# A change to a kernel

A Trainium2 kernel in Tile. Each change is traced through the code before it is run; then its result is given, and at the end why.

## The inputs

From the reference program:

~~~python
kernel_name = 'mk_adj_resnorm_d2_adj_256_572df4'
def setup_inputs(seed: int = 0):
    np.random.seed(seed)
    _w = jnp.asarray
    def _rec_inputs():
        import jax
        import jax.numpy as jnp
        _gk = jax.random.key(seed)
        x = -0.0002928 + 1 * jax.random.normal(jax.random.fold_in(_gk, 1), (16, 1024, 256), jnp.float32)
        _a = jax.random.bernoulli(jax.random.fold_in(_gk, 2), 0.015625, (1024, 1024))
        _a = jnp.logical_or(_a, jnp.swapaxes(_a, -1, -2))
        _a = jnp.logical_or(_a, jnp.eye(1024, dtype=bool))
        _af = _a.astype(jnp.float32)
        _af = _af * jax.random.uniform(jax.random.fold_in(_gk, 3), (1024, 1024), jnp.float32, 0.05, 5.06092)
        adj = _af
        return x, adj
    x, adj = _rec_inputs()
    def _L0_gnn_setup():
        import jax, jax.numpy as jnp
        import numpy as np
        HEADS = 4
        key = jax.random.key(seed)
        k1, k2, k3 = jax.random.split(key, 3)
        B, N, C = (16, 1024, 256)
        x = jax.random.normal(k1, (B, N, C), dtype=jnp.float32)
        para = jnp.ones((1, C, 32, 32), dtype=jnp.float32)
        adj = jax.random.normal(k2, (N, N), dtype=jnp.float32)
        kv_w = jax.random.normal(k3, (C, 2 * C), dtype=jnp.float32) * 0.02
        return {'x': x, 'para': para, 'adj': adj, 'kv_w': kv_w}
    _L0_gnn_all = _L0_gnn_setup()
    _L0_gnn_in = {k: v for k, v in _L0_gnn_all.items() if k in ('para', 'kv_w', )}
    del _L0_gnn_all
    def _L1_gnn_setup():
        import jax, jax.numpy as jnp
        import numpy as np
        N = 6890
        B = 32
        IN_DIM = 256
        HID_DIM = 128
        def _make_adj(key):
            a = jax.random.uniform(key, (N, N), dtype=jnp.float32)
            a = (a < 0.001).astype(jnp.float32)
            a = jnp.maximum(a, a.T)
            deg = jnp.sum(a, axis=1, keepdims=True)
            return a / jnp.maximum(deg, 1.0)
        def _graph_conv(x, adj, w_loop, w_neigh, b):
            loop = jnp.einsum('bnd,dh->bnh', x, w_loop)
            neigh = jnp.einsum('nm,bmh->bnh', adj, jnp.einsum('bnd,dh->bnh', x, w_neigh))
            return loop + neigh + b
        key = jax.random.key(seed)
        k = jax.random.split(key, 8)
        s1 = 1.0 / np.sqrt(IN_DIM)
        s2 = 1.0 / np.sqrt(HID_DIM)
        return {'x': jax.random.normal(k[0], (B, N, IN_DIM), dtype=jnp.float32), 'adj': _make_adj(k[1]), 'w1_loop': jax.random.normal(k[2], (IN_DIM, HID_DIM), dtype=jnp.float32) * s1, 'w1_neigh': jax.random.normal(k[3], (IN_DIM, HID_DIM), dtype=jnp.float32) * s1, 'b1': jnp.zeros((HID_DIM,), dtype=jnp.float32), 'w2_loop': jax.random.normal(k[4], (HID_DIM, IN_DIM), dtype=jnp.float32) * s2, 'w2_neigh': jax.random.normal(k[5], (HID_DIM, IN_DIM), dtype=jnp.float32) * s2, 'b2': jnp.zeros((IN_DIM,), dtype=jnp.float32)}
    _L1_gnn_all = _L1_gnn_setup()
    _L1_gnn_in = {k: v for k, v in _L1_gnn_all.items() if k in ('w1_loop', 'w1_neigh', 'b1', 'w2_loop', 'w2_neigh', 'b2', )}
    del _L1_gnn_all
    return {
        "x": x,
        "adj": adj,
        "L0_gnn_para": _L0_gnn_in["para"],
        "L0_gnn_kv_w": _L0_gnn_in["kv_w"],
        "L1_gnn_w1_loop": _L1_gnn_in["w1_loop"],
        "L1_gnn_w1_neigh": _L1_gnn_in["w1_neigh"],
        "L1_gnn_b1": _L1_gnn_in["b1"],
        "L1_gnn_w2_loop": _L1_gnn_in["w2_loop"],
        "L1_gnn_w2_neigh": _L1_gnn_in["w2_neigh"],
        "L1_gnn_b2": _L1_gnn_in["b2"],
    }
~~~

## The kernel

This version passes the check below.

~~~python
import math
from contextlib import ExitStack
import concourse.bass as bass
import concourse.tile as tile
from concourse import mybir
from concourse.bass import ts
from concourse.masks import make_identity
from concourse._compat import with_exitstack
F32 = mybir.dt.float32
I32 = mybir.dt.int32
AF = mybir.ActivationFunctionType
ALU = mybir.AluOpType
AX = mybir.AxisListType
@with_exitstack
def kernel_body(
    ctx: ExitStack,
    tc: tile.TileContext,
    x: bass.AP,
    adj: bass.AP,
    para: bass.AP,
    kv_w: bass.AP,
    w1_loop: bass.AP,
    w1_neigh: bass.AP,
    b1: bass.AP,
    w2_loop: bass.AP,
    w2_neigh: bass.AP,
    b2: bass.AP,
    out: bass.AP,
):
    nc = tc.nc
    B, N, C = x.shape
    P = 128
    NT = N // P
    NC = C // P
    HEADS = 4
    HD = C // HEADS
    HID = w1_loop.shape[1]
    FB = 512
    NJ = N // FB
    TJ = FB // P
    EPS = 1e-5
    EPS2 = EPS / 2.25
    QSCALE = (1.0 + 1e-06) / (math.sqrt(HD) + 1e-06)
    DEN_MIN = 1e-25
    DEN_MAX = 1e28
    ROWS = 15
    S = 32
    NB = N // S
    UNITS = [(pair, j) for pair in range(NC) for j in range(NJ)]
    Q = P // S
    const = ctx.enter_context(tc.tile_pool(name="const", bufs=1))
    xpool = ctx.enter_context(tc.tile_pool(name="xpool", bufs=2))
    work = ctx.enter_context(tc.tile_pool(name="work", bufs=1))
    small = ctx.enter_context(tc.tile_pool(name="small", bufs=4))
    psum = ctx.enter_context(tc.tile_pool(name="psum", bufs=2, space=bass.MemoryType.PSUM))
    def big_psum(name):
        return psum.tile([P, N], F32, tag="big", name=name, bufs=3)
    def bank_psum(name):
        return psum.tile([P, FB], F32, tag="bank", name=name, bufs=2)
    def load_x(b, name):
        xb = xpool.tile([P, NT, C], F32, tag="x", name=f"x_{name}")
        nc.sync.dma_start(out=xb, in_=x[b].rearrange("(t p) c -> p t c", p=P))
        return xb
    def row_tile(name):
        return work.tile([P, N], F32, tag="row", name=name, bufs=ROWS)
    def load_blocked(b, name):
        tiles = []
        for cc in range(NC):
            t = row_tile(f"xB_{name}_{cc}")
            for a in range(Q):
                c0 = cc * P + a * S
                nc.sync.dma_start(
                    out=t[a * S:(a + 1) * S, :].rearrange("k (bn r) -> k bn r", r=S),
                    in_=x[b, :, c0:c0 + S].rearrange("(bn k) r -> k bn r", k=S))
            tiles.append(t)
        return tiles
    x_first = load_x(0, "0")
    kvw_sb = const.tile([P, NC, 2 * C], F32, name="kvw_sb")
    nc.scalar.dma_start(out=kvw_sb, in_=kv_w.rearrange("(cc p) f -> p cc f", p=P))
    adj_sb = const.tile([P, NT, N], F32, name="adj_sb")
    para_sb = const.tile([P, NC, N], F32, name="para_sb")
    w1l_sb = const.tile([P, NC, HID], F32, name="w1l_sb")
    w1n_sb = const.tile([P, NC, HID], F32, name="w1n_sb")
    w2l_sb = const.tile([HID, C], F32, name="w2l_sb")
    w2n_sb = const.tile([HID, C], F32, name="w2n_sb")
    b1_sb = const.tile([HID, 1], F32, name="b1_sb")
    b2_sb = const.tile([P, C], F32, name="b2_sb")
    def load_adj():
        for t in range(NT):
            nc.sync.dma_start(out=adj_sb[:, t, :], in_=adj[t * P:(t + 1) * P, :])
        nc.sync.dma_start(out=para_sb, in_=para.rearrange("o (cc p) a b -> p (o cc) (a b)", p=P))
    def load_weights():
        nc.sync.dma_start(out=w1l_sb, in_=w1_loop.rearrange("(cc p) f -> p cc f", p=P))
        nc.sync.dma_start(out=w1n_sb, in_=w1_neigh.rearrange("(cc p) f -> p cc f", p=P))
        nc.sync.dma_start(out=w2l_sb, in_=w2_loop)
        nc.sync.dma_start(out=w2n_sb, in_=w2_neigh)
        nc.sync.dma_start(out=b1_sb, in_=b1.rearrange("(p o) -> p o", o=1))
        nc.sync.dma_start(out=b2_sb, in_=b2.rearrange("(o f) -> o f", o=1).to_broadcast([P, C]))
        for w in (w2l_sb, w2n_sb, b2_sb):
            nc.gpsimd.tensor_scalar_mul(w, w, 1.0 / 3.0)
    ident = const.tile([P, P], F32, name="ident")
    make_identity(nc, ident)
    neg_half = const.tile([P, NB], F32, name="neg_half")
    nc.gpsimd.memset(neg_half, -0.5)
    ones_sb = const.tile([P, 1], F32, name="ones_sb")
    nc.gpsimd.memset(ones_sb, 1.0)
    fold = const.tile([P, Q, S], F32, name="fold")
    nc.vector.tensor_reduce(fold[:, 0, :], ident.rearrange("p (i k) -> p k i", k=S), AX.X, ALU.add)
    for a in range(1, Q):
        nc.vector.tensor_copy(fold[:, a, :], fold[:, 0, :])
    quarter = const.tile([P, Q], F32, name="quarter")
    nc.vector.tensor_reduce(quarter, ident.rearrange("p (i k) -> p i k", k=S), AX.X, ALU.add)
    den_min = const.tile([P, N // S], F32, name="den_min")
    nc.gpsimd.memset(den_min, 1.0)
    den_max = const.tile([P, N // S], F32, name="den_max")
    nc.gpsimd.memset(den_max, 1.0)
    adjT_sb = const.tile([P, NT, N], F32, name="adjT_sb")
    def adj_blocked(mt):
        t = row_tile(f"adjB_{mt}")
        for a in range(Q):
            nc.sync.dma_start(
                out=t[a * S:(a + 1) * S, :].rearrange("k (bn r) -> k bn r", r=S),
                in_=adj[:, mt * P + a * S:mt * P + (a + 1) * S].rearrange("(bn k) r -> k bn r", k=S))
        return t
    def channel_major(blocked, name):
        dst = work.tile([P, NC, N], F32, tag="xT", name=name, bufs=2)
        for cc in range(NC):
            nc.vector.transpose(dst[:, cc, :], blocked[cc])
        return dst
    def prepare_first(xb):
        xT = work.tile([P, NC, N], F32, tag="xT", name="xT_0", bufs=2)
        c_col = small.tile([P, NT], F32, tag="c_col", name="c_col_0", bufs=2)
        for cc in range(NC):
            pt = big_psum(f"xT_ps_{cc}")
            for t in range(NT):
                nc.tensor.transpose(pt[:, ts(t, P)], xb[:, t, ts(cc, P)], ident)
            for j in range(NJ):
                (nc.vector.tensor_copy if j else nc.scalar.copy)(xT[:, cc, ts(j, FB)], pt[:, ts(j, FB)])
        nc.vector.tensor_reduce(c_col, xb, AX.X, ALU.add)
        nc.vector.tensor_scalar_mul(c_col, c_col, 1.0 / C)
        return xT, c_col
    def first_row(c_col):
        pc = big_psum("mean_ps")
        for t in range(NT):
            nc.tensor.transpose(pc[:, ts(t, P)], c_col[:, t:t + 1].to_broadcast([P, P]), ident)
        c_row = work.tile([P, N], F32, tag="c_row", name="c_row_0")
        nc.scalar.copy(c_row, pc)
        return c_row
    def prepare(blocked, name):
        xT = channel_major(blocked, f"xT_{name}")
        part = small.tile([P, NC, NB], F32, tag="part", name=f"part_{name}", bufs=2)
        for cc in range(NC):
            nc.vector.tensor_reduce(part[:, cc, :], blocked[cc].rearrange("p (bn r) -> p bn r", r=S), AX.X, ALU.add)
        return xT, part
    def fold_sums(part, name):
        pm = bank_psum(f"{name}_ps")
        for cc in range(NC):
            nc.tensor.matmul(pm[:, 0:NB], fold.rearrange("p a k -> p (a k)"), part[:, cc, :],
                             start=(cc == 0), stop=(cc == NC - 1))
        return pm[:, 0:NB]
    def means(part, name):
        mean = small.tile([P, NB], F32, tag="mean", name=f"mean_{name}", bufs=2)
        nc.vector.tensor_scalar_mul(mean, fold_sums(part, f"mean_{name}"), 1.0 / C)
        c_row = work.tile([P, N], F32, tag="c_row", name=f"c_row_{name}")
        nc.vector.transpose(c_row.rearrange("p (bn k) -> p bn k", k=S), mean.unsqueeze(2).to_broadcast([P, NB, S]))
        own = small.tile([P, NT, Q], F32, tag="own", name=f"own_{name}", bufs=1)
        nc.vector.tensor_mul(own, mean.rearrange("p (t i) -> p t i", i=Q),
                             quarter.unsqueeze(1).to_broadcast([P, NT, Q]))
        c_col = small.tile([P, NT], F32, tag="c_col", name=f"c_col_{name}", bufs=2)
        nc.vector.tensor_reduce(c_col, own, AX.X, ALU.add)
        return c_row, c_col
    def statistics(mv, xb, ts_, name):
        for t in ts_:
            st = small.tile([P, nc.vector.BN_STATS_DIM], F32, tag="st", name=f"st_{name}_{t}")
            nc.vector.bn_stats(st, xb[:, t, :])
            nc.vector.bn_aggr(mv[:, t, :], st)
    def reciprocal_deviation(mv, name, eps):
        rstd = small.tile([P, NT], F32, tag="rstd", name=f"rstd_{name}", bufs=2)
        nc.vector.tensor_scalar_add(rstd, mv[:, :, 1], eps)
        nc.gpsimd.tensor_tensor(rstd, rstd, neg_half[:, 0:NT], ALU.pow)
        return rstd
    def normalize(mv, rstd, xb):
        for t in range(NT):
            nc.vector.tensor_scalar(xb[:, t, :], xb[:, t, :], mv[:, t, 0:1], rstd[:, t:t + 1],
                                    op0=ALU.subtract, op1=ALU.mult)
    def layernorm(xb, name):
        mv = small.tile([P, NT, 2], F32, tag="mv", name=f"mv_{name}", bufs=2)
        statistics(mv, xb, range(NT), name)
        normalize(mv, reciprocal_deviation(mv, name, EPS), xb)
    def by_node(t):
        return t.rearrange("p (bn r) -> p bn r", r=S)
    class BlockedNorm:
        def __init__(self, xB, sums, name):
            self.xB, self.sums, self.name = xB, sums, name
        def mean(self):
            mean = small.tile([P, NB], F32, tag="mean", name=f"mean1_{self.name}", bufs=2)
            nc.vector.tensor_scalar_mul(mean, fold_sums(self.sums, f"sum1_{self.name}"), 1.0 / C)
            for cc in range(NC):
                x_cc = by_node(self.xB[cc])
                nc.vector.tensor_sub(x_cc, x_cc, mean.unsqueeze(2).to_broadcast([P, NB, S]))
        def squares(self):
            self.part = small.tile([P, NC, NB], F32, tag="part", name=f"sq_part_{self.name}", bufs=2)
            for cc in range(NC):
                sq = row_tile(f"sq_{self.name}_{cc}")
                nc.scalar.activation(sq, self.xB[cc], AF.Square)
                nc.vector.tensor_reduce(self.part[:, cc, :], by_node(sq), AX.X, ALU.add)
        def variance(self):
            self.rstd = small.tile([P, NB], F32, tag="rstd1", name=f"rstd1_{self.name}", bufs=2)
            nc.vector.tensor_scalar(self.rstd, fold_sums(self.part, f"sum2_{self.name}"), 1.0 / C, EPS,
                                    op0=ALU.mult, op1=ALU.add)
            nc.gpsimd.tensor_tensor(self.rstd, self.rstd, neg_half, ALU.pow)
        def scale(self):
            for cc in range(NC):
                x_cc = by_node(self.xB[cc])
                nc.vector.tensor_mul(x_cc, x_cc, self.rstd.unsqueeze(2).to_broadcast([P, NB, S]))
        def spread(self):
            self.x1T = channel_major(self.xB, f"x1T_{self.name}")
            self.x1 = xpool.tile([P, NT, C], F32, tag="x", name=f"x1_{self.name}")
            for cc in range(NC):
                src = self.xB[cc].rearrange("p (t i r) -> p t i r", i=Q, r=S)
                for i in range(Q):
                    for a in range(Q):
                        c0 = cc * P + a * S
                        nc.sync.dma_start(out=self.x1[i * S:(i + 1) * S, :, c0:c0 + S],
                                          in_=src[a * S:(a + 1) * S, :, i, :])
    def keys(b, xT, between=lambda: None):
        kT = work.tile([P, NC, N], F32, tag="kT", name=f"kT_{b}")
        for kb in range(NC):
            if kb == 1:
                between()
            pk = big_psum(f"k_ps_{b}_{kb}")
            for j in range(NJ):
                for cc in range(NC):
                    nc.tensor.matmul(pk[:, ts(j, FB)], kvw_sb[:, cc, ts(kb, P)], xT[:, cc, ts(j, FB)],
                                     start=(cc == 0), stop=(cc == NC - 1))
            nc.scalar.copy(kT[:, kb, :], pk)
        return kT
    def values(b, xT, copy=nc.scalar.copy):
        v = work.tile([P, NT, C], F32, tag="v", name=f"v_{b}")
        per = FB // C
        for g in range(NT // per):
            pv = bank_psum(f"v_ps_{b}_{g}")
            for i in range(per):
                for cc in range(NC):
                    nc.tensor.matmul(pv[:, ts(i, C)], xT[:, cc, ts(g * per + i, P)], kvw_sb[:, cc, C:2 * C],
                                     start=(cc == 0), stop=(cc == NC - 1))
            copy(v[:, g * per:(g + 1) * per, :], pv.rearrange("p (i c) -> p i c", c=C))
        return v
    class Queries:
        def __init__(self, b, xb, c_row, c_col):
            self.b, self.xb, self.c_row, self.c_col = b, xb, c_row, c_col
            self.wg = {}
            self.pg = None
        def weigh(self, t):
            self.likeness(t)
            self.times_adj(t)
        def likeness(self, t):
            wg = row_tile(f"wg_{self.b}_{t}")
            nc.scalar.activation(wg, self.c_row, AF.Abs, bias=self.c_col[:, t:t + 1], scale=-1.0)
            nc.scalar.activation(wg, wg, AF.Tanh, scale=-0.5)
            self.wg[t] = wg
        def times_adj(self, t):
            wg = self.wg[t]
            nc.vector.scalar_tensor_tensor(wg, wg, 1.0, adj_sb[:, t, :], op0=ALU.add, op1=ALU.mult)
        def step(self, t):
            if t == 0:
                self.pg = [big_psum(f"g_ps_{self.b}_{cb}") for cb in range(NC)]
            wg = self.wg.pop(t)
            for cb in range(NC):
                for j in range(NJ):
                    nc.tensor.matmul(self.pg[cb][:, ts(j, FB)], self.xb[:, t, ts(cb, P)], wg[:, ts(j, FB)],
                                     start=(t == 0), stop=(t == NT - 1))
        def end(self):
            qT = work.tile([P, NC, N], F32, tag="qT", name=f"qT_{self.b}")
            for cb in range(NC):
                nc.vector.tensor_mul(qT[:, cb, :], self.pg[cb], para_sb[:, cb, :])
                nc.scalar.activation(qT[:, cb, :], qT[:, cb, :], AF.Relu, scale=QSCALE)
            return qT
    class Attention:
        def __init__(self, b, xB, qT, kT, v):
            self.b, self.xB, self.qT, self.kT, self.v = b, xB, qT, kT, v
            self.sums = small.tile([P, NC, NB], F32, tag="sums", name=f"sums_{b}", bufs=2)
        def scores(self, u):
            b, (pair, j) = self.b, UNITS[u]
            self.pr = []
            for mt in range(NT):
                ps = big_psum(f"s_{b}_{u}_{mt}")
                for s in range(2):
                    rows = slice(s * HD, (s + 1) * HD)
                    nc.tensor.matmul(ps[:, ts(s, FB)], self.kT[rows, pair, ts(mt, P)], self.qT[rows, pair, ts(j, FB)],
                                     start=True, stop=True)
                pr = row_tile(f"pr_{b}_{u}_{mt}")
                nc.scalar.activation(pr, ps, AF.Exp)
                self.pr.append(pr)
                if mt == 1:
                    acc = row_tile(f"acc_{b}_{u}")
                    nc.vector.tensor_add(acc, self.pr[0], pr)
                elif mt > 1:
                    nc.vector.tensor_add(acc, acc, pr)
            accB = row_tile(f"accB_{b}_{u}")
            nc.vector.transpose(accB, acc)
            self.part = small.tile([P, N // S], F32, tag="den_part", name=f"den_part_{b}_{u}", bufs=2)
            nc.vector.tensor_reduce(self.part, by_node(accB), AX.X, ALU.add)
        def outputs(self, u):
            b, (pair, j) = self.b, UNITS[u]
            pav = bank_psum(f"av_{b}_{u}")
            for mt in range(NT):
                for s in range(2):
                    nc.tensor.matmul(pav[s * HD:(s + 1) * HD, :],
                                     self.v[:, mt, pair * P + s * HD:pair * P + (s + 1) * HD],
                                     self.pr[mt][:, ts(s, FB)], start=(mt == 0), stop=(mt == NT - 1))
            self.o = work.tile([P, FB], F32, tag="o", name=f"o_{b}_{u}")
            nc.vector.transpose(self.o, pav)
        def add(self, u):
            b, (pair, j) = self.b, UNITS[u]
            half = FB // S
            pd = bank_psum(f"den_ps_{b}_{u}")
            den = pd[:, 0:2 * half]
            nc.tensor.matmul(den, fold.rearrange("p a k -> p (a k)"), self.part, start=True, stop=True)
            rden = small.tile([P, half], F32, tag="rden", name=f"rden_{b}_{u}", bufs=2)
            for s in range(2):
                rows = slice(s * HD, (s + 1) * HD)
                nc.vector.reciprocal(rden[rows, :], den[rows, ts(s, half)])
            nc.vector.tensor_tensor(den_min, den_min, den, ALU.min)
            nc.vector.tensor_tensor(den_max, den_max, den, ALU.max)
            o = by_node(self.o)
            nc.vector.tensor_mul(o, o, rden.unsqueeze(2).to_broadcast([P, half, S]))
            dst = by_node(self.xB[pair][:, ts(j, FB)])
            nc.vector.tensor_add(dst, dst, o)
            nc.vector.tensor_reduce(self.sums[:, pair, ts(j, half)], dst, AX.X, ALU.add)
    def safe_attention(b, xb, qT, kT, v):
        for pair in range(NC):
            for j in range(NJ):
                pav = bank_psum(f"zav_{b}_{pair}_{j}")
                den = small.tile([P, TJ, 2], F32, tag="den", name=f"zden_{b}_{pair}_{j}", bufs=2)
                for s in range(2):
                    rows = slice(s * HD, (s + 1) * HD)
                    probs = []
                    for i in range(TJ):
                        t = j * TJ + i
                        ps = big_psum(f"zs_{b}_{pair}_{t}_{s}")
                        for mj in range(NJ):
                            nc.tensor.matmul(ps[:, ts(mj, FB)], qT[rows, pair, ts(t, P)],
                                             kT[rows, pair, ts(mj, FB)], start=True, stop=True)
                        nmax = small.tile([P, 1], F32, tag="nmax", name=f"znmax_{b}_{pair}_{t}_{s}")
                        nc.vector.tensor_reduce(nmax, ps, AX.X, ALU.max, negate=True)
                        pr = row_tile(f"zpr_{b}_{pair}_{t}_{s}")
                        nc.scalar.activation(pr, ps, AF.Exp, bias=nmax, accum_out=den[:, i, s:s + 1])
                        probs.append(pr)
                    for mt in range(NT):
                        pt = big_psum(f"zpT_ps_{b}_{pair}_{j}_{s}_{mt}")
                        for i in range(TJ):
                            nc.tensor.transpose(pt[:, ts(i, P)], probs[i][:, ts(mt, P)], ident)
                        pT = work.tile([P, FB], F32, tag="row", name=f"zpT_{b}_{pair}_{j}_{s}_{mt}", bufs=ROWS)
                        nc.vector.tensor_copy(pT, pt[:, 0:FB])
                        nc.tensor.matmul(pav[rows, :], v[:, mt, pair * P + s * HD:pair * P + (s + 1) * HD], pT,
                                         start=(mt == 0), stop=(mt == NT - 1))
                oT = row_tile(f"zoT_{b}_{pair}_{j}")[:, 0:FB]
                nc.scalar.copy(oT, pav)
                rden = small.tile([P, TJ, 2], F32, tag="zrden", name=f"zrden_{b}_{pair}_{j}", bufs=2)
                nc.vector.reciprocal(rden, den)
                po = bank_psum(f"zo_ps_{b}_{pair}_{j}")
                for i in range(TJ):
                    nc.tensor.transpose(po[:, ts(i, P)], oT[:, ts(i, P)], ident)
                for i in range(TJ):
                    t = j * TJ + i
                    for s in range(2):
                        cols = slice(pair * P + s * HD, pair * P + (s + 1) * HD)
                        nc.vector.scalar_tensor_tensor(
                            xb[:, t, cols], po[:, i * P + s * HD:i * P + (s + 1) * HD], rden[:, i, s:s + 1],
                            xb[:, t, cols], op0=ALU.mult, op1=ALU.add)
    def blocked_of(xb, name):
        tiles = []
        for cc in range(NC):
            t = row_tile(f"x1B_{name}_{cc}")
            dst = t.rearrange("p (t i r) -> p t i r", i=Q, r=S)
            for i in range(Q):
                for a in range(Q):
                    c0 = cc * P + a * S
                    nc.sync.dma_start(out=dst[a * S:(a + 1) * S, :, i, :], in_=xb[i * S:(i + 1) * S, :, c0:c0 + S])
            tiles.append(t)
        return tiles
    class GraphConv:
        def __init__(self, b, x, xT):
            self.b, self.x, self.xT = b, x, xT
        def first(self, halfway=None):
            b, xT = self.b, self.xT
            p1 = big_psum(f"t1_ps_{b}")
            for t in range(NT):
                for cc in range(NC):
                    nc.tensor.matmul(p1[:, ts(t, HID)], xT[:, cc, ts(t, P)], w1n_sb[:, cc, :],
                                     start=(cc == 0), stop=(cc == NC - 1))
            t1 = row_tile(f"t1_{b}").rearrange("p (t f) -> p t f", f=HID)
            nc.scalar.copy(t1, p1.rearrange("p (t f) -> p t f", f=HID))
            self.h1T = row_tile(f"h1T_{b}")
            self.h1 = row_tile(f"h1_{b}")
            for j in range(NJ):
                if j and halfway:
                    halfway()
                ph = bank_psum(f"h1_ps_{b}_{j}")
                for cc in range(NC):
                    nc.tensor.matmul(ph, w1l_sb[:, cc, :], xT[:, cc, ts(j, FB)], start=(cc == 0), stop=False)
                for mt in range(NT):
                    nc.tensor.matmul(ph, t1[:, mt, :], adjT_sb[:, mt, ts(j, FB)], start=False, stop=(mt == NT - 1))
                nc.scalar.activation(self.h1T[:, ts(j, FB)], ph, AF.Relu, bias=b1_sb)
            self.turn(0)
        def turn(self, j):
            pt = bank_psum(f"h1n_ps_{self.b}_{j}")
            for i in range(TJ):
                nc.tensor.transpose(pt[:, ts(i, P)], self.h1T[:, ts(j * TJ + i, P)], ident)
            nc.scalar.copy(self.h1[:, ts(j, FB)], pt)
        def second(self):
            self.turn(1)
            for j in range(NJ):
                self.neighbours(j)
        def neighbours(self, j):
            if j == 0:
                self.uT = row_tile(f"uT_{self.b}")
            pu = bank_psum(f"u_ps_{self.b}_{j}")
            for mt in range(NT):
                nc.tensor.matmul(pu, self.h1[:, ts(mt, P)], adjT_sb[:, mt, ts(j, FB)],
                                 start=(mt == 0), stop=(mt == NT - 1))
            nc.scalar.copy(self.uT[:, ts(j, FB)], pu)
        def last(self):
            b, x = self.b, self.x
            per = N // C
            for g in range(NT // per):
                p2 = big_psum(f"h2_ps_{b}_{g}")
                for i in range(per):
                    t = g * per + i
                    nc.tensor.matmul(p2[:, ts(i, C)], self.uT[:, ts(t, P)], w2n_sb, start=True, stop=False)
                    nc.tensor.matmul(p2[:, ts(i, C)], self.h1T[:, ts(t, P)], w2l_sb, start=False, stop=True)
                z = row_tile(f"z_{b}_{g}").rearrange("p (i c) -> p i c", c=C)
                nc.vector.tensor_add(z, p2.rearrange("p (i c) -> p i c", c=C),
                                     b2_sb.unsqueeze(1).to_broadcast([P, per, C]))
                rows = slice(g * per, (g + 1) * per)
                nc.vector.scalar_tensor_tensor(x[:, rows, :], z, 0.0, x[:, rows, :], op0=ALU.max, op1=ALU.add)
        def moments(self):
            self.mv = small.tile([P, NT, 2], F32, tag="mv", name=f"mv_{self.b}", bufs=2)
            statistics(self.mv, self.x, range(NT), f"g{self.b}")
            self.rstd = reciprocal_deviation(self.mv, f"g{self.b}", EPS2)
        def finish(self, dst):
            normalize(self.mv, self.rstd, self.x)
            nc.sync.dma_start(out=dst.rearrange("(t p) c -> p t c", p=P), in_=self.x)
    def run():
        xT, c_col = prepare_first(x_first)
        load_adj()
        xB = load_blocked(0, "a0")
        load_weights()
        start = {}
        def first_weights():
            start["q"] = Queries(0, x_first, first_row(c_col), c_col)
            start["q"].weigh(0)
        kT = keys(0, xT, first_weights)
        q = start["q"]
        for t in (1, 2):
            q.likeness(t)
        v = values(0, xT, nc.vector.tensor_copy)
        for t in (1, 2):
            q.times_adj(t)
        for t in range(NT):
            if t + 3 < NT:
                q.weigh(t + 3)
            q.step(t)
        qT = q.end()
        conv = None
        for b in range(B):
            more = b + 1 < B
            att = Attention(b, xB, qT, kT, v)
            if more:
                xb = load_x(b + 1, str(b + 1))
            ready = {}
            def first():
                if conv:
                    conv.first()
                ready["xT"], ready["part"] = prepare(load_blocked(b + 1, str(b + 1)), str(b + 1))
            def second():
                if conv:
                    conv.second()
            def last():
                if conv:
                    conv.last()
            between = [first, second, last] if more else [None, None, None]
            for u in range(len(UNITS)):
                if b == 0:
                    tiles = [adj_blocked(mt) for mt in range(2 * u, 2 * u + 2)]
                att.scores(u)
                att.outputs(u)
                if u == 2 and more:
                    q = Queries(b + 1, xb, *ready["mean"])
                    for t in range(3):
                        q.weigh(t)
                if u < 3 and between[u] is not None:
                    between[u]()
                if u < 3:
                    att.add(u)
                if u == 1 and more:
                    ready["mean"] = means(ready["part"], str(b + 1))
                if b == 0:
                    for k, mt in enumerate(range(2 * u, 2 * u + 2)):
                        nc.vector.transpose(adjT_sb[:, mt, :], tiles[k])
            norm = BlockedNorm(xB, att.sums, str(b))
            if more:
                xT = ready["xT"]
                for t in range(3, NT):
                    q.likeness(t)
                q.times_adj(3)
                q.step(0)
                att.add(3)
                q.times_adj(4)
                if conv:
                    conv.moments()
                q.step(1)
                q.times_adj(5)
                q.step(2)
                q.step(3)
                norm.mean()
                q.times_adj(6)
                q.times_adj(7)
                q.step(4)
                norm.squares()
                q.step(5)
                q.step(6)
                norm.variance()
                if conv:
                    conv.finish(out[b - 1])
                xB = load_blocked(b + 1, f"a{b + 1}")
                q.step(7)
                qT = q.end()
                norm.scale()
                norm.spread()
                kT, v = keys(b + 1, xT), values(b + 1, xT)
            else:
                conv.first(lambda: att.add(3))
                norm.mean()
                norm.squares()
                conv.turn(1)
                conv.neighbours(0)
                norm.variance()
                conv.neighbours(1)
                conv.last()
                norm.scale()
                norm.spread()
                conv.moments()
                conv.finish(out[b - 1])
            conv = GraphConv(b, norm.x1, norm.x1T)
        conv.first()
        conv.second()
        conv.last()
        conv.moments()
        conv.finish(out[B - 1])
    with tc.manual_schedule():
        run()
    good = small.tile([P, 2], F32, tag="good", name="good", bufs=1)
    ext = small.tile([P, 2], F32, tag="ext", name="ext", bufs=1)
    nc.vector.tensor_reduce(ext[:, 0:1], den_min, AX.X, ALU.min)
    nc.vector.tensor_reduce(ext[:, 1:2], den_max, AX.X, ALU.max)
    nc.vector.tensor_single_scalar(good[:, 0:1], ext[:, 0:1], DEN_MIN, op=ALU.is_ge)
    nc.vector.tensor_single_scalar(good[:, 1:2], ext[:, 1:2], DEN_MAX, op=ALU.is_le)
    nc.vector.tensor_mul(good[:, 0:1], good[:, 0:1], good[:, 1:2])
    pn = bank_psum("good_ps")
    nc.tensor.matmul(pn[0:1, 0:1], good[:, 0:1], ones_sb, start=True, stop=True)
    n_good = small.tile([1, 1], I32, tag="n_good", name="n_good", bufs=1)
    nc.vector.tensor_copy(n_good, pn[0:1, 0:1])
    count = nc.values_load(n_good[0:1, 0:1])
    with tc.If(count < P):
        with tc.For_i(0, B, 1) as b:
            xb = load_x(b, "z")
            xT, part = prepare(load_blocked(b, "z"), "z")
            q = Queries("z", xb, *means(part, "z"))
            kT, v = keys("z", xT), values("z", xT)
            for t in range(NT):
                q.weigh(t)
                q.step(t)
            safe_attention("z", xb, q.end(), kT, v)
            layernorm(xb, "za")
            conv = GraphConv("z", xb, channel_major(blocked_of(xb, "z"), "x1T_z"))
            conv.first()
            conv.second()
            conv.last()
            conv.moments()
            conv.finish(out[b])
_INS = ['x', 'adj', 'L0_gnn_para', 'L0_gnn_kv_w', 'L1_gnn_w1_loop', 'L1_gnn_w1_neigh', 'L1_gnn_b1',
        'L1_gnn_w2_loop', 'L1_gnn_w2_neigh', 'L1_gnn_b2']
_OUTS = [((16, 1024, 256), 'float32')]
def kernel(**inputs):
    import numpy as _np
    import concourse.bacc as _bacc
    import concourse.tile as _tile
    from concourse import mybir as _mybir
    from concourse.bass_utils import run_bass_kernel_spmd as _run
    nc = _bacc.Bacc("TRN2", target_bir_lowering=False, num_devices=1)
    arrays, args = {}, []
    for name in _INS:
        a = _np.ascontiguousarray(inputs[name])
        arrays[f"in_{name}_dram"] = a
        args.append(nc.dram_tensor(f"in_{name}_dram", a.shape, _mybir.dt.from_np(a.dtype), kind="ExternalInput").ap())
    for i, (shape, dtype) in enumerate(_OUTS):
        dt = _mybir.dt.from_np(_np.dtype(dtype))
        args.append(nc.dram_tensor(f"out_{i}_dram", shape, dt, kind="ExternalOutput").ap())
    with _tile.TileContext(nc) as tc:
        kernel_body(tc, *args)
    r = _run(nc, [arrays], core_ids=[0])
    got = tuple(r.results[0][f"out_{i}_dram"] for i in range(len(_OUTS)))
    return got[0]
~~~

## The check

Each version is built for the chip and then run in the instruction-level simulator with its race detector on. The run must end, and the outputs must be finite and agree with the reference within bounds. A version can fail by a data race, a semaphore race, a deadlock, NaN or inf, wrong values, a read of memory that it has not written, or a refusal by the build. The simulator fills memory that was never written with NaN and refuses most reads of bytes that still belong to an earlier tile. Tile gives a tile its slot at its first write; tiles of one tag take their slots in the order in which the code first writes them, while other ready work may be reordered; a deadlock over slots is found when the kernel is built. The race detector takes semaphore waits and drains, with what follows from them, as order. Queue order serves between TensorE's matmuls and transposes, except in the row-tile case below; on another engine it does not order a compute instruction's write after an earlier compute instruction's read, whatever the distance. It also counts as data races, when nothing orders them, two engines on one PSUM bank and 32-partition quadrant, reads included; two matmuls from different row tiles of one tiling mode into one bank and quadrant; and two Pool instructions in which different Q7 cores both read or both write the same 16 partitions, the cores being counted from each operand's start partition. A wait on an engine's compute instruction covers its earlier compute instructions. Most reads of SBUF or PSUM bytes last written under another tensor's name are refused, padding included.

## Change 1, to the kernel above

~~~diff
--- before.py
+++ after.py
@@ -55,6 +55,8 @@
     psum = ctx.enter_context(tc.tile_pool(name="psum", bufs=2, space=bass.MemoryType.PSUM))
     def big_psum(name):
         return psum.tile([P, N], F32, tag="big", name=name, bufs=3)
+    def half_psum(name):
+        return big_psum(name)[:, 0:FB]
     def bank_psum(name):
         return psum.tile([P, FB], F32, tag="bank", name=name, bufs=2)
     def load_x(b, name):
@@ -74,7 +76,10 @@
                     in_=x[b, :, c0:c0 + S].rearrange("(bn k) r -> k bn r", k=S))
             tiles.append(t)
         return tiles
-    x_first = load_x(0, "0")
+    x_first = xpool.tile([P, NT, C], F32, tag="x", name="x_0")
+    for t0 in range(0, NT, 2):
+        nc.sync.dma_start(out=x_first[:, t0:t0 + 2, :],
+                          in_=x[0, t0 * P:(t0 + 2) * P, :].rearrange("(t p) c -> p t c", p=P))
     kvw_sb = const.tile([P, NC, 2 * C], F32, name="kvw_sb")
     nc.scalar.dma_start(out=kvw_sb, in_=kv_w.rearrange("(cc p) f -> p cc f", p=P))
     adj_sb = const.tile([P, NT, N], F32, name="adj_sb")
@@ -130,13 +135,16 @@
     def prepare_first(xb):
         xT = work.tile([P, NC, N], F32, tag="xT", name="xT_0", bufs=2)
         c_col = small.tile([P, NT], F32, tag="c_col", name="c_col_0", bufs=2)
-        for cc in range(NC):
-            pt = big_psum(f"xT_ps_{cc}")
-            for t in range(NT):
-                nc.tensor.transpose(pt[:, ts(t, P)], xb[:, t, ts(cc, P)], ident)
-            for j in range(NJ):
-                (nc.vector.tensor_copy if j else nc.scalar.copy)(xT[:, cc, ts(j, FB)], pt[:, ts(j, FB)])
-        nc.vector.tensor_reduce(c_col, xb, AX.X, ALU.add)
+        pts = [[half_psum(f"xT_ps_0_{cc}") for cc in range(NC)], [bank_psum(f"xT_ps_1_{cc}") for cc in range(NC)]]
+        for j in range(NJ):
+            for t in range(j * TJ, (j + 1) * TJ):
+                for cc in range(NC):
+                    nc.tensor.transpose(pts[j][cc][:, ts(t - j * TJ, P)], xb[:, t, ts(cc, P)], ident)
+            for cc in range(NC):
+                (nc.vector.tensor_copy if cc else nc.scalar.copy)(xT[:, cc, ts(j, FB)], pts[j][cc])
+        for j in range(NJ):
+            rows = slice(j * TJ, (j + 1) * TJ)
+            nc.vector.tensor_reduce(c_col[:, rows], xb[:, rows, :], AX.X, ALU.add)
         nc.vector.tensor_scalar_mul(c_col, c_col, 1.0 / C)
         return xT, c_col
     def first_row(c_col):
@@ -174,13 +182,13 @@
             st = small.tile([P, nc.vector.BN_STATS_DIM], F32, tag="st", name=f"st_{name}_{t}")
             nc.vector.bn_stats(st, xb[:, t, :])
             nc.vector.bn_aggr(mv[:, t, :], st)
-    def reciprocal_deviation(mv, name, eps):
-        rstd = small.tile([P, NT], F32, tag="rstd", name=f"rstd_{name}", bufs=2)
+    def reciprocal_deviation(mv, name, eps, count=NT):
+        rstd = small.tile([P, NT], F32, tag="rstd", name=f"rstd_{name}", bufs=2)[:, 0:count]
         nc.vector.tensor_scalar_add(rstd, mv[:, :, 1], eps)
-        nc.gpsimd.tensor_tensor(rstd, rstd, neg_half[:, 0:NT], ALU.pow)
+        nc.gpsimd.tensor_tensor(rstd, rstd, neg_half[:, 0:count], ALU.pow)
         return rstd
-    def normalize(mv, rstd, xb):
-        for t in range(NT):
+    def normalize(mv, rstd, xb, count=NT):
+        for t in range(count):
             nc.vector.tensor_scalar(xb[:, t, :], xb[:, t, :], mv[:, t, 0:1], rstd[:, t:t + 1],
                                     op0=ALU.subtract, op1=ALU.mult)
     def layernorm(xb, name):
@@ -397,7 +405,7 @@
             for j in range(NJ):
                 if j and halfway:
                     halfway()
-                ph = bank_psum(f"h1_ps_{b}_{j}")
+                ph = half_psum(f"h1_ps_{b}_{j}")
                 for cc in range(NC):
                     nc.tensor.matmul(ph, w1l_sb[:, cc, :], xT[:, cc, ts(j, FB)], start=(cc == 0), stop=False)
                 for mt in range(NT):
@@ -405,7 +413,7 @@
                 nc.scalar.activation(self.h1T[:, ts(j, FB)], ph, AF.Relu, bias=b1_sb)
             self.turn(0)
         def turn(self, j):
-            pt = bank_psum(f"h1n_ps_{self.b}_{j}")
+            pt = half_psum(f"h1n_ps_{self.b}_{j}")
             for i in range(TJ):
                 nc.tensor.transpose(pt[:, ts(i, P)], self.h1T[:, ts(j * TJ + i, P)], ident)
             nc.scalar.copy(self.h1[:, ts(j, FB)], pt)
@@ -416,25 +424,28 @@
         def neighbours(self, j):
             if j == 0:
                 self.uT = row_tile(f"uT_{self.b}")
-            pu = bank_psum(f"u_ps_{self.b}_{j}")
+            pu = half_psum(f"u_ps_{self.b}_{j}")
             for mt in range(NT):
                 nc.tensor.matmul(pu, self.h1[:, ts(mt, P)], adjT_sb[:, mt, ts(j, FB)],
                                  start=(mt == 0), stop=(mt == NT - 1))
             nc.scalar.copy(self.uT[:, ts(j, FB)], pu)
+        def outer(self, g, per, p2):
+            for i in range(per):
+                t = g * per + i
+                nc.tensor.matmul(p2[:, ts(i, C)], self.uT[:, ts(t, P)], w2n_sb, start=True, stop=False)
+                nc.tensor.matmul(p2[:, ts(i, C)], self.h1T[:, ts(t, P)], w2l_sb, start=False, stop=True)
+        def residual(self, g, per, p2):
+            z = row_tile(f"z_{self.b}_{g}")[:, 0:per * C].rearrange("p (i c) -> p i c", c=C)
+            nc.vector.tensor_add(z, p2.rearrange("p (i c) -> p i c", c=C),
+                                 b2_sb.unsqueeze(1).to_broadcast([P, per, C]))
+            rows = self.x[:, g * per:(g + 1) * per, :]
+            nc.vector.scalar_tensor_tensor(rows, z, 0.0, rows, op0=ALU.max, op1=ALU.add)
         def last(self):
-            b, x = self.b, self.x
             per = N // C
             for g in range(NT // per):
-                p2 = big_psum(f"h2_ps_{b}_{g}")
-                for i in range(per):
-                    t = g * per + i
-                    nc.tensor.matmul(p2[:, ts(i, C)], self.uT[:, ts(t, P)], w2n_sb, start=True, stop=False)
-                    nc.tensor.matmul(p2[:, ts(i, C)], self.h1T[:, ts(t, P)], w2l_sb, start=False, stop=True)
-                z = row_tile(f"z_{b}_{g}").rearrange("p (i c) -> p i c", c=C)
-                nc.vector.tensor_add(z, p2.rearrange("p (i c) -> p i c", c=C),
-                                     b2_sb.unsqueeze(1).to_broadcast([P, per, C]))
-                rows = slice(g * per, (g + 1) * per)
-                nc.vector.scalar_tensor_tensor(x[:, rows, :], z, 0.0, x[:, rows, :], op0=ALU.max, op1=ALU.add)
+                p2 = big_psum(f"h2_ps_{self.b}_{g}")
+                self.outer(g, per, p2)
+                self.residual(g, per, p2)
         def moments(self):
             self.mv = small.tile([P, NT, 2], F32, tag="mv", name=f"mv_{self.b}", bufs=2)
             statistics(self.mv, self.x, range(NT), f"g{self.b}")
@@ -442,6 +453,24 @@
         def finish(self, dst):
             normalize(self.mv, self.rstd, self.x)
             nc.sync.dma_start(out=dst.rearrange("(t p) c -> p t c", p=P), in_=self.x)
+        def ending(self, dst):
+            per = FB // C
+            parts = []
+            def leave(g, mv, rstd):
+                rows = self.x[:, g * per:(g + 1) * per, :]
+                normalize(mv, rstd, rows, per)
+                nc.sync.dma_start(out=dst[g * per * P:(g + 1) * per * P, :].rearrange("(t p) c -> p t c", p=P), in_=rows)
+            for g in range(NT // per):
+                p2 = (bank_psum if g % 2 else half_psum)(f"h2e_ps_{g}")
+                self.outer(g, per, p2)
+                self.residual(g, per, p2)
+                mv = small.tile([P, per, 2], F32, tag="mv_e", name=f"mv_e_{g}", bufs=2)
+                statistics(mv, self.x[:, g * per:(g + 1) * per, :], range(per), f"e{g}")
+                rstd = reciprocal_deviation(mv, f"e{g}", EPS2, per)
+                if parts:
+                    leave(*parts.pop())
+                parts.append((g, mv, rstd))
+            leave(*parts.pop())
     def run():
         xT, c_col = prepare_first(x_first)
         load_adj()
@@ -483,8 +512,10 @@
             between = [first, second, last] if more else [None, None, None]
             for u in range(len(UNITS)):
                 if b == 0:
-                    tiles = [adj_blocked(mt) for mt in range(2 * u, 2 * u + 2)]
+                    tile = adj_blocked(u)
                 att.scores(u)
+                if u and not (conv and more):
+                    att.add(u - 1)
                 att.outputs(u)
                 if u == 2 and more:
                     q = Queries(b + 1, xb, *ready["mean"])
@@ -492,13 +523,12 @@
                         q.weigh(t)
                 if u < 3 and between[u] is not None:
                     between[u]()
-                if u < 3:
+                if conv and more and u < 3:
                     att.add(u)
                 if u == 1 and more:
                     ready["mean"] = means(ready["part"], str(b + 1))
                 if b == 0:
-                    for k, mt in enumerate(range(2 * u, 2 * u + 2)):
-                        nc.vector.transpose(adjT_sb[:, mt, :], tiles[k])
+                    nc.vector.transpose(adjT_sb[:, u, :], tile)
             norm = BlockedNorm(xB, att.sums, str(b))
             if more:
                 xT = ready["xT"]
@@ -506,11 +536,14 @@
                     q.likeness(t)
                 q.times_adj(3)
                 q.step(0)
-                att.add(3)
+                if conv:
+                    att.add(3)
                 q.times_adj(4)
                 if conv:
                     conv.moments()
                 q.step(1)
+                if not conv:
+                    att.add(3)
                 q.times_adj(5)
                 q.step(2)
                 q.step(3)
@@ -529,6 +562,9 @@
                 qT = q.end()
                 norm.scale()
                 norm.spread()
+                if b == 0:
+                    for mt in range(len(UNITS), NT):
+                        nc.vector.transpose(adjT_sb[:, mt, :], adj_blocked(mt))
                 kT, v = keys(b + 1, xT), values(b + 1, xT)
             else:
                 conv.first(lambda: att.add(3))
@@ -546,9 +582,7 @@
             conv = GraphConv(b, norm.x1, norm.x1T)
         conv.first()
         conv.second()
-        conv.last()
-        conv.moments()
-        conv.finish(out[B - 1])
+        conv.ending(out[B - 1])
     with tc.manual_schedule():
         run()
     good = small.tile([P, 2], F32, tag="good", name="good", bufs=1)
~~~

### Trace

1. The diff in order.
   - `half_psum`: the first bank of a two-bank "big" tile (3 slots).
   - `x_first`: four DMAs into one xpool tile.
   - `prepare_first`: four one-bank PSUM tiles, copies by `cc`, and a reduce in two halves.
   - `reciprocal_deviation` and `normalize`: a `count`.
   - `GraphConv`: `h1`, `h1n` and `u` move from "bank" to "big"; `last` is split into `outer` and `residual`; `ending` is new, with tag "mv_e".
   - `run`: one `adj_blocked` per unit ("row" tag) and four more after `spread`; `att.add(u - 1)` moves between `scores(u)` and `outputs(u)` for b=0 and b=15; `add(3)` moves.

2. `x_first`. t0 = 0, 2, 4, 6 covers rows 0-255, 256-511, 512-767 and 768-1023, so all eight t-slices are written under the name x_0 before the transposes. Closed.

3. `prepare_first`. For j=0, t=0..3 goes to columns 0..511 of two half tiles. For j=1, t=4..7 goes to `ts(t - 4, P)` of two bank tiles. That is two big and two bank slots, within 3 and 2. Each tile is 2 KiB wide and read by one engine: Scalar for cc=0, Vector for cc=1. Could they share a bank? The big slots are two banks each and the bank slots one each, 3*2+2 = 8 banks, all disjoint. `c_col` columns 0..3 and 4..7 are both written before the scaling. Closed.

4. `half_psum` in `GraphConv`. `ph` and `turn(0)`'s tile take big slots one at a time, each released by a Scalar read. In `first(halfway)` at b=15, the halfway call is `add(3)`, which takes a bank slot; `pav` of unit 3 is already drained by its transpose. Closed.

5. `ending`. per = 512/256 = 2, g = 0..3. `p2` is [P, 512]. `z` is written as [P, 2, 256] and read in the same shape. With `parts`, two "mv_e" tiles and two "rstd" tiles are live (g and g-1), and both tags have 2 bufs. `neg_half[:, 0:2]` is inside NB=32. `leave` covers rows g*256..g*256+255, and the last pop handles g=3. Closed.

6. adjT coverage. Units 0..3 write mt 0..3 and the late loop writes mt 4..7. The first reader is `conv.first()` in b=1, later in the code. In `run`, `tile` becomes a local name; the pools are reached through `xpool.tile` and similar attributes, so nothing in `run` needs the module. Closed.

7. The moved `add`. Which `self.part` does `add(u - 1)` read? At b=0, u=1, `scores(1)` ends with `self.part = small.tile(... name=f"den_part_{b}_{u}")` and its reduce. Only then comes `att.add(u - 1)`, whose matmul takes `self.part`, now den_part_0_1. `self.o` is still unit 0's, because `outputs(1)` has not run. So unit 0's outputs are divided by unit 1's denominators. Unit 1 gets those of unit 2, and unit 2 gets those of unit 3. `add(3)` alone is matched. In b=15 the same happens.

8. Would the values show it? Scores have a spread of a few units and go through Exp, so sums of different query blocks and heads differ by factors. The residual keeps x, but an error of that size in three quarters of the attention of two batches survives the layernorm. If the run ends, its values are wrong.

9. The stale name also changes an engine dependence. On TensorE the order is now: scores(u) matmuls, den matmul, outputs(u) matmuls. The den matmul waits for part(u), hence for accB(u), hence for every `pr` of unit u. Does the "row" tag still have room, with `ROWS = 15`? Live in b=0:
   - u=0: xB 2, adjB 1, pr 8, acc 1, accB 1 = 13; no add runs before outputs.
   - u=1 and u=2: also 13. The two rows of `load_blocked(1)` are freed by `prepare`.
   - u=3: `weigh(0..2)` at u=2 left three wg tiles, whose readers `q.step(0..2)` come after unit 3. The sum is xB 2 + wg 3 + adjB 1 + pr 8 + acc 1 = 15, and accB is the sixteenth.

10. The passing code holds even more rows there (two adjB, 17 in all). What let it go on? There `outputs(3)` follows `scores(3)` directly on TensorE. The matmul for mt=0 needs only pr[0], so pr[0] is released once it and the add have read it, while Scalar waits for the slot of a later `pr`. Each later output matmul frees another slot.

11. Does that release remain? pr[0..7] are released only after outputs(3) reads them. Those matmuls queue behind den_ps_0_2, which reads den_part_0_3, produced from accB. accB needs a slot. Other candidates:
    - acc is accB's own source.
    - xB[1] is written by the adds to come, and both xB tiles by `norm.mean()` after them.
    - wg[0..2] wait for `q.step`, later on TensorE.
    - adjB_3 is released by `nc.vector.transpose(adjT_sb[:, u, :], tile)`, which stands after the accB transpose on Vector.

    With engine streams in code order, which `tc.manual_schedule()` suggests, all fifteen slots are held behind the request for the sixteenth. The cycle is accB slot → outputs(3) → den matmul → part(3) → accB.

12. Could reordering break it? The adjB_3 transpose depends only on its DMA, so a scheduler free to lift it above accB's transpose would free one slot. The meaning of `manual_schedule` is not printed. If that lifting happened, the build would go through and step 7's wrong denominators would be what remains.

13. b=15, u=3: xB 2 + pr 8 + acc + accB = 12, with no wg and no adjB, so no cycle there. For b=1..14 the add stays after outputs, and u=3 has 2 + 3 + 8 + 2 = 15, as before.

14. Weighing. The wrong denominators hold on every schedule that finishes. The slot cycle in b=0, unit 3 comes earlier, at build time, if the manual schedule keeps each engine's code order. The hand-placed calls under that context point to code order, so the forecast is a deadlock over "row" slots, with wrong values as the alternative.

Verdict before the run: it deadlocks (chance of passing: 2 in 100).

### Result

The version deadlocked.

~~~text
DeadlockException: Deadlock detected!
Tile accB_0_3_631 (needed by I-632, InstStreamTranspose from kernel.py::309) is waiting for a slot of tag 'row' of pool 'work' (bufs=15); all of that tag's slots are held by acc_0_3_593, adjB_3_578, pr_0_3_0_586, pr_0_3_1_591, pr_0_3_2_598, pr_0_3_3_604, pr_0_3_4_610, pr_0_3_5_616, pr_0_3_6_622, pr_0_3_7_628, wg_1_0_565, wg_1_1_569, wg_1_2_573, xB_a0_0_146, xB_a0_1_151.
If the tiles on a line above must be live at the same time, raise bufs= for their tag or give some of them another tag.
  line 635, in kernel: with _tile.TileContext(nc) as tc:
~~~

## Trying a fix

Steps 7 and 11 found it: accB_0_3_631 asks for a sixteenth 'row' slot with bufs=15 taken by the fifteen listed tiles, pr_0_3_0_586 among them. `add(u - 1)` must read its own unit's denominators; keeping `part` by unit does that, so the moved call can stay.

~~~diff
--- before.py
+++ after.py
@@ -289,4 +289,5 @@
             self.b, self.xB, self.qT, self.kT, self.v = b, xB, qT, kT, v
             self.sums = small.tile([P, NC, NB], F32, tag="sums", name=f"sums_{b}", bufs=2)
+            self.part = {}
         def scores(self, u):
             b, (pair, j) = self.b, UNITS[u]
@@ -308,6 +309,6 @@
             accB = row_tile(f"accB_{b}_{u}")
             nc.vector.transpose(accB, acc)
-            self.part = small.tile([P, N // S], F32, tag="den_part", name=f"den_part_{b}_{u}", bufs=2)
-            nc.vector.tensor_reduce(self.part, by_node(accB), AX.X, ALU.add)
+            self.part[u] = small.tile([P, N // S], F32, tag="den_part", name=f"den_part_{b}_{u}", bufs=2)
+            nc.vector.tensor_reduce(self.part[u], by_node(accB), AX.X, ALU.add)
         def outputs(self, u):
             b, (pair, j) = self.b, UNITS[u]
@@ -325,5 +326,5 @@
             pd = bank_psum(f"den_ps_{b}_{u}")
             den = pd[:, 0:2 * half]
-            nc.tensor.matmul(den, fold.rearrange("p a k -> p (a k)"), self.part, start=True, stop=True)
+            nc.tensor.matmul(den, fold.rearrange("p a k -> p (a k)"), self.part[u], start=True, stop=True)
             rden = small.tile([P, half], F32, tag="rden", name=f"rden_{b}_{u}", bufs=2)
             for s in range(2):
~~~

The den matmul of unit 2 now needs only den_part_0_2, so outputs(3) can run and free pr_0_3_0 for accB. Two den_part slots hold units u-1 and u. In the bank tag, pd(2) and pav(3) need two slots; pav(2) is drained before the adds of unit 3, so both fit. The remaining risk is a second fault in the late adjB loads, the moved PSUM tiles or `ending`, none of which shows one. Chance of passing: 88 in 100.

The patched version passed the check.

The run confirms that the slot cycle is gone and the values agree; it was not run on a chip. The patch cures the fault and gives up nothing of the change: `att.add(u - 1)` stays before `att.outputs(u)`. "now needs only den_part_0_2" is too narrow: the matmul also reads `fold` and needs a bank slot. `run` could instead save each unit's `part` and pass it to `add`. The other hunks were not tested alone.

## Why change 1 failed

The rule that decides is the check's and the message's: a tile waits for a slot of its tag, and a deadlock over slots is found when the kernel is built. Before the change, `att.add(u)` ran before the next `scores` rebound `self.part`, and `outputs(3)` followed `scores(3)` directly on TensorE, so its matmuls freed slots. The change put the den matmul of unit 2 in front of `outputs(3)` and let it read den_part_0_3, which waits for accB_0_3. The patch restores neither order: `add(2)` still runs after `scores(3)`, and its matmul still stands in front of `outputs(3)`. It makes that matmul read den_part_0_2, which does not wait for accB_0_3, so the matmuls of `outputs(3)` behind it can run and free slots, although the demand stays one above the slots.

On a chip. The build stops while the instructions are being ordered, so no program exists and nothing reaches a chip.

The trace in hindsight. Steps 7 and 9 to 11 decided it. Step 3 is false in "Each tile is 2 KiB wide": the two from `half_psum` are views of [P, N] tiles, 4 KiB per partition, of which 2 KiB is used. Step 1's "four one-bank PSUM tiles" is false for the same reason: two of the four are two-bank tiles. Step 12 left open whether the adjB_3 transpose could be lifted; the message settles that it was not. Steps 11 and 12 rested on a guess about `manual_schedule`. Step 8's size of error was an estimate, and the wrong denominators of step 7 were not run; the patched version lacks that fault, since `self.part[u]` gives each `add` its own unit's sums.

To carry over. When a call is moved across another that rebinds an attribute it reads, work out which tile the moved read now names, and whether a queued matmul that waits for that tile stands in front of the reads that release the slots the tile needs.
